# A change to a kernel

A Trainium2 kernel in raw Bass. Each change is traced through the code before it is run; then its result is given, and at the end why.

## The inputs

From the reference program:

~~~python
kernel_name = 'mk_gnn_preln_d2_gnn_r64_2a3422'
~~~

The reference program's inputs, by name, type and shape:

~~~text
x: float32 [100000, 128]
src: int32 [50000]
dst: int32 [50000]
edge_weight: float32 [50000]
L0_gnn_Ws: float32 [3, 128, 128]
L0_gnn_att_src: float32 [3, 128]
L0_gnn_att_dst: float32 [3, 128]
L0_gnn_bias: float32 [3, 128]
L1_gnn_We0: float32 [256, 128]
L1_gnn_be0: float32 [128]
L1_gnn_Wn0: float32 [256, 128]
L1_gnn_bn0: float32 [128]
L1_gnn_We1: float32 [384, 128]
L1_gnn_be1: float32 [128]
L1_gnn_Wn1: float32 [256, 128]
L1_gnn_bn1: float32 [128]
L1_gnn_We2: float32 [384, 128]
L1_gnn_be2: float32 [128]
L1_gnn_Wn2: float32 [256, 128]
L1_gnn_bn2: float32 [128]
~~~

## The kernel

This version passes the check below. Parts that the changes do not touch are left out, as marked.

~~~python
import numpy as np
import concourse.bass as bass
from concourse import mybir
from contextlib import ExitStack
N = 100000
E = 50000
C = 128
P = 128
U = 4
GE = -(-E // (P * U))
EP = GE * P * U
NB = GE * U * 2
BJ = 7
MW = 2
W = C + 8
WM = W // MW
BP = NB // BJ
ROWS = EP + NB + N
NODE0 = EP + NB
GN = N // (P * U)
MG = 4
MU = MG * U
NM = -(-N // (P * MU))
GT = NM * MG
LP = (N - (NM - 1) * P * MU) // MU
TAIL = N - GN * P * U
TP, TU = 80, 2
MAPP, MAPN = 125, 800
UN = 20
# ... lines 30 to 37 stand in the diff
EPS = 1e-5
SLOPE = 0.2
NEWTON = 3
LN_LAG, NSC = 16, 3
LASTS, FIRSTS = range(2)
UE = 6
# ... lines 44 to 61 left out
def pipeline(eng, groups, work, un, base=0):
    low = min(lag for lag, _ in work)
    work = [(lag - low, fn) for lag, fn in work]
# ... lines 65 to 67 left out
    def step(s, i):
        for lag, fn in work:
            g = s - lag
            if i is not None or 0 <= g < groups:
                fn(Turn(i, g + base, un, base))
# ... lines 73 to 79 left out
def unrolled(eng, groups, work, un, longer=()):
    low = min(lag for lag, _ in work)
    for s in range(groups + max(lag for lag, _ in work) - low):
        for lag, fn in work:
            if 0 <= s - lag + low < groups + (LN_LAG if fn in longer else 0):
                fn(Turn(None, s - lag + low, un))
def after(eng, sem, g, back=1):
    if g.i is not None or g.c >= back:
        eng.wait_ge(sem, g.count(1 - back))
def after_dma(eng, sem, g, each=16, since=0):
    if g.i is not None or g.c - since >= g.un:
        eng.wait_ge(sem, g.uses(0, each, since))
def after_dma_of(eng, sems, g, back, each=16, since=0):
# ... lines 93 to 108 left out
def build(nc, x, edges, edge_w, dst_rows, src_lookups, bnd_rows, bnd_cols, bnd_numbers, slot_numbers, node_numbers,
# ... lines 110 to 113 left out
    V, S, T, Q = nc.vector, nc.scalar, nc.tensor, nc.gpsimd
    ds = bass.ds
    NT = GE * U
    def dram(name, shape, dt=f32):
        return nc.dram_tensor(name, shape, dt, kind="Internal").ap()
# ... lines 119 to 128 left out
    far_rows = dram("far_rows", [NT, P])
    tile_fars = dram("tile_fars", [1, NT])
    dots = dram("dots", [2, EP])
    own_scalars = [dram(f"own_scalars{k}", [NT, P]) for k in range(2)]
    decays = dram("decays", [NT, P])
# ... lines 134 to 136 left out
    with ExitStack() as ctx:
# ... lines 138 to 141 left out
        def sem(name):
            in_phase.append(nc.alloc_semaphore(name=name))
            return in_phase[-1]
# ... lines 145 to 149 left out
        def settle(eng):
            if eng.engine not in settled:
                settled[eng.engine] = nc.alloc_semaphore(name=f"settled_{len(settled)}")
            eng.sem_inc(settled[eng.engine], 1)
        def sems(name, n=4):
            return [sem(f"{name}{k}") for k in range(n)]
        banks = [ctx.enter_context(nc.psum_tensor(f"bank{k}", [P, U, P], f32)) for k in range(8)]
# ... lines 157 to 161 left out
        ident = sb("ident", [P, P])
# ... lines 163 to 199 left out
            before = sb("before", [GE, 1], f32, c1)
# ... lines 201 to 415 left out
            return {k: sem(f"{name}_{k}") for k in ("stats", "moments", "var", "root", "rstd", "shift", "done")}
# ... lines 417 to 429 left out
            V.tensor_scalar(t["sc"][0:p, 0, 0:u], t["mv"][0:p, 0:u, 1], EPS, None, ALU.add).then_inc(z["var"], 1)
# ... lines 431 to 437 left out
            V.scalar_tensor_tensor(out=t["sc"][0:p, 3, 0:u], in0=t["mv"][0:p, 0:u, 0], scalar=-1.0,
                                   in1=t["sc"][0:p, 2, 0:u], op0=ALU.mult, op1=ALU.mult).then_inc(z["shift"], 1)
# ... lines 440 to 455 left out
        with ExitStack() as c2:
# ... lines 457 to 488 left out
            with nc.Block() as block:
# ... lines 490 to 498 left out
                        def fn(g):
                            sp.wait_ge(ready, g.count())
                            settle(sp)
                            sp.dma_start(group_of(macro_rows(to, g, first), g), of[g][0:parts(g), :, :])\
                              .then_inc(landed[g.c % 2], 16)
# ... lines 504 to 554 left out
                        def fn(g):
                            p = parts(g)
                            pe.wait_ge(ready, g.count())
                            after(pe, copied, g)
                            for k in range(U):
                                last = T.transpose(bank[:, k, 0:p], of[g][0:p, k, :], ident[0:p, 0:p])
                            last.then_inc(made, 1)
                        return fn
                    def product(m):
                        def fn(g):
                            p = parts(g)
                            pe.wait_ge(d_c0 if m == 0 else d_ad[m - 1], g.count())
                            after_both(pe, c_re[m], g, LAG_P[m] - LAG_ZP[m], d_sg[m])
                            T.matmul(banks[2 + m][:, :, 0:p], lhsT=gat_w[:, m, :], rhs=xT[m][g][:, :, 0:p],
                                     start=True, stop=True).then_inc(d_mm[m], 1)
                        return fn
                    def back(m):
                        def fn(g):
                            p = parts(g)
                            pe.wait_ge(d_ad[m], g.count())
                            after_both(pe, c_rw[m], g, LAG_B[m] - LAG_ZB[m], d_rw[m])
                            for k in range(U):
                                last = T.transpose(banks[5 + m][0:p, k, :], xT[m + 1][g][:, k, 0:p], ident[:, :])
                            last.then_inc(d_tr[m], 1)
                        return fn
                    def zproduct(m):
                        def fn(g):
                            p = parts(g)
                            pe.wait_ge(c_c0 if m == 0 else c_re[m - 1], g.count())
                            after_both(pe, d_sg[m], g, LAG_ZP[m] - LAG_P[m] + 1, c_re[m])
                            T.matmul(banks[2 + m][:, :, 0:p], lhsT=wn[m][:, 0, :], rhs=zT[m][g][:, :, 0:p],
                                     start=True, stop=True).then_inc(c_mm[m], 1)
                        return fn
                    def zback(m):
                        def fn(g):
                            p = parts(g)
                            pe.wait_ge(c_re[m], g.count())
                            after_both(pe, d_rw[m], g, LAG_ZB[m] - LAG_B[m] + 1, c_rw[m])
                            for k in range(U):
                                last = T.transpose(banks[5 + m][0:p, k, :], zT[m + 1][g][:, k, 0:p], ident[:, :])
                            last.then_inc(c_tr[m], 1)
# ... lines 596 to 621 left out
                        def fn(g):
                            p = parts(g)
                            a.wait_ge(made, g.count())
                            after(a, used, g, back)
                            S.activation(to[g][:, :, 0:p], bank[:, :, 0:p], ACT.Copy).then_inc(copied, 1)
                        return fn
                    def gate(m):
                        def fn(g):
                            p = parts(g)
                            a.wait_ge(d_mm[m], g.count())
                            after(a, d_ad[m], g, 2)
                            S.activation(sg[m][g][:, :, 0:p], banks[2 + m][:, :, 0:p], ACT.Sigmoid,
                                         bias=gat_b[:, m:m + 1]).then_inc(d_sg[m], 1)
                        return fn
                    def relu(m):
                        def fn(g):
                            p = parts(g)
                            a.wait_ge(c_mm[m], g.count())
                            if m < 2:
                                after(a, c_mm[m + 1], g, 2)
                            after(a, c_tr[m], g, 2)
                            S.activation(zT[m + 1][g][:, :, 0:p], banks[2 + m][:, :, 0:p], ACT.Relu,
                                         bias=node_b[:, m:m + 1]).then_inc(c_re[m], 1)
# ... lines 645 to 652 left out
                def _(v):
                    n_norm = [0]
                    def step(ins):
                        n_norm[0] += 1
                        ins.then_inc(norm_step, 1)
# ... lines 658 to 714 left out
                        def fn(g):
                            p = parts(g)
                            v.wait_ge(d_sg[m], g.count())
                            after(v, d_tr[m], g, 4 if m < 2 else 2)
                            V.tensor_tensor(xT[m + 1][g][:, :, 0:p], xT[m][g][:, :, 0:p], sg[m][g][:, :, 0:p],
                                            ALU.add).then_inc(d_ad[m], 1)
# ... lines 721 to 737 left out
                        def fn(g):
                            p = parts(g)
                            v.wait_ge(c_tr[m], g.count())
                            stored(g, r_st[2 + m])
                            if m < 2:
                                V.tensor_copy(ro[2 + m][g][0:p, :, :], banks[5 + m][0:p, :, :]).then_inc(c_rw[m], 1)
                            else:
                                V.tensor_tensor(ro[4][g][0:p, :, :], banks[5 + m][0:p, :, :],
                                                group_of(of_macro(mid, g), g), ALU.add).then_inc(c_rw[m], 1)
                        return fn
                    unrolled(v, GT, [(LAG_P[m] + 1, add(m)) for m in range(3)]
                             + [(1, newton), (0, stats(0, xm, x_ld))]
                             + [(LAG_B[0], rows_of(0)), (1, newton), (LAG_B[1], rows_of(1)), (LAG_B[2], rows_of(2))]
                             + [(16, stats(1, mid, None)), (LAG_ZB[0], zrows_of(0)), (1, newton), (LAG_ZB[1], zrows_of(1)),
                                (1, shifts), (LAG_ZB[2], zrows_of(2)), (0, scales)], UN, (scales, newton, shifts))
        end_phase()
# ... lines 754 to 763 stand in the diff
        def of_ring(name, n, shape=(P, U, P), dt=f32, c=None):
            return [sb(f"{name}{k}", list(shape), dt, c) for k in range(n)]
        def group_rows(t, g):
            return t[g * P * U:(g + 1) * P * U, :].rearrange("(p u) c -> p u c", p=P)
        def landed(eng, sem, g, each=16):
            eng.wait_ge(sem[g % len(sem)], (g // len(sem) + 1) * each)
        def left(eng, sem, g, each=16):
            if g >= len(sem):
                landed(eng, sem, g - len(sem), each)
        def all_landed(eng, sem, groups, each=16):
            for g in range(max(0, groups - len(sem)), groups):
                landed(eng, sem, g, each)
        def edges_pass(first_rows, first_gathered):
            ld, stored, ds_ = sems("edges_loaded", ER), sems("own_rows_stored", 8), sems("dots_stored", 4)
            norm_step, shifted, done = (sem(f"edges_norm_{k}") for k in ("step", "shifted", "done"))
# ... lines 779 to 894 left out
                                 .then_inc(first_gathered[g], 16)
# ... lines 896 to 903 stand in the diff
            gx = gathered_before or sems(f"g{l}_gathered", XR)
            looked = sem(f"g{l}_lookups_kept")
            ol, gl, rl_, xl = (sems(f"g{l}_{k}", n) for k, n in (("own_loaded", OR), ("decay_loaded", 4), ("rows_stored", 4),
                                                               ("raw_loaded", XQ)))
            sl, dl = sems(f"g{l}_scalars_loaded", 2), sems(f"g{l}_dots_stored", 2)
            pre_ld, pre_v, pre_p, pre_st, decay_st, far_ld = (sem(f"g{l}_{k}") for k in (
                "own_scalars_loaded", "own_scalar_step", "own_scalars_turned", "own_scalars_stored", "decays_stored",
                "tile_fars_loaded"))
            vb, pb, ab = (sem(f"g{l}_{k}") for k in ("softmax_step", "softmax_turned", "softmax_weights"))
            sdot, scaled, selfed, turned, summed, product, tanh, half, new, joined, back, copied, dotted, dots_out = (
                sem(f"g{l}_{k}") for k in ("source_dots", "scaled", "self_added", "turned", "summed", "product", "tanh", "half",
                                           "new_rows", "rows_joined", "turned_back", "copied", "dotted", "dots_copied"))
            rl, ns = sem(f"g{l}_last_marks_loaded"), sems(f"g{l}_norm_rows_stored", 3)
            norm_step, normed = sem(f"g{l}_norm_step"), sem(f"g{l}_normed")
            n_pre, n_seg, n_norm = [0], [0], [0]
            marks = {}
            with ExitStack() as c2:
# ... lines 921 to 927 left out
                if last_layer:
                    hn = of_ring(f"g{l}_hn", 3, c=c2)
                    marked = sb(f"g{l}_marked", [P, NT], f32, c2)
                    st = of_ring(f"g{l}_st", 2, (P, SG * U, 6), c=c2)
                    ms = of_ring(f"g{l}_ms", 2, (P, 4, SG * U), c=c2)
# ... lines 933 to 939 stand in the diff
                mx, ls = of_ring(f"g{l}_mx", 2, (ST, P + 1), c=c2), of_ring(f"g{l}_ls", 2, (ST, P + 1), c=c2)
# ... lines 941 to 947 stand in the diff
                kn = sb(f"g{l}_kn", [GE, 3, U * P], f32, c2)
                own_d, own_e = sb(f"g{l}_own_d", [GE, U * P], f32, c2), sb(f"g{l}_own_e", [GE, U * P], f32, c2)
# ... lines 950 to 956 stand in the diff
                        def pre(ins):
                            n_pre[0] += 1
                            ins.then_inc(pre_v, 1)
# ... lines 960 to 992 left out
                        def step(ins):
                            n_seg[0] += 1
                            ins.then_inc(vb, 1)
                        def seen():
                            v.wait_ge(vb, n_seg[0])
# ... lines 998 to 1102 stand in the diff
                            landed(v, ol, g)
                            for u in range(U):
# ... lines 1105 to 1108 left out
                        def sum_edges(g):
# ... lines 1110 to 1116 left out
                        def new_rows(g):
# ... lines 1118 to 1125 left out
                            ins.then_inc(norm_step, 1)
# ... lines 1127 to 1144 stand in the diff
                            norm(V.tensor_tensor(f_, t[:, :, 1], t[:, :, 4], ALU.add))
# ... lines 1146 to 1162 left out
                            norm(V.tensor_tensor(y_, y_, mask, ALU.mult))
# ... lines 1164 to 1172 stand in the diff
                            if g == 0:
                                for k in range(2):
                                    sp.dma_start(own_s[:, k, :], dots[k:k + 1, :].rearrange("a (g e) -> (a g) e", g=GE))\
                                      .then_inc(pre_ld, 16)
# ... lines 1177 to 1179 left out
                        def store_own_scalars(g):
                            if g == 0:
                                sp.wait_ge(pre_v, marks["own"])
                                sp.dma_start(own_scalars[0].rearrange("(g u) e -> g (u e)", u=U), own_d[:, :])\
                                  .then_inc(pre_st, 16)
# ... lines 1185 to 1206 stand in the diff
                        def load_own(g):
                            ready(sp, new, g - OR + 1)
                            sp.dma_start(xo[g % OR][:, :, :], group_rows(own_of(l), g)).then_inc(ol[g % OR], 16)
                        def load_raw(g):
                            ready(sp, joined, g - XQ + 1)
                            sp.dma_start(xr[g % XQ][:, :, :], group_rows(raw_rows, g)).then_inc(xl[g % XQ], 16)
                        def store_rows(g):
                            sp.wait_ge(new, g + 1)
                            to = mid_rows if last_layer else tables[l + 1]
                            sp.dma_start(group_rows(to, g), xn[g % XN][:, :, :])\
                              .then_inc(rl_[g % 4], 16)
                        def load_marks(g):
                            if g == 0:
                                sp.dma_start(marked[:, :], last_marks).then_inc(rl, 16)
                        def store_normed(g):
                            sp.wait_ge(normed, g + 1)
                            sp.dma_start(group_rows(tables[LAYERS], g), hn[g % 3][:, :, :]).then_inc(ns[g % 3], 16)
# ... lines 1224 to 1233 stand in the diff
                        else:
                            all_landed(sp, dl, GE)
                    @block.gpsimd
                    def _(q):
                        def gather(g):
                            if g < G0:
                                return
# ... lines 1241 to 1247 stand in the diff
                                q.indirect_dma_start(
                                    out=xs[g % XR][:, u, :], out_offset=None, in_=tables[l],
# ... lines 1250 to 1254 left out
                    def _(pe):
# ... lines 1256 to 1258 left out
                        pe.wait_ge(pre_v, marks["row"])
                        T.transpose(banks[7][0:GE, 0, 0:1], pre_row[:, 2, 1:GE + 1], ident[0:1, 0:1]).then_inc(pre_p, 1)
                        pe.wait_ge(pre_v, marks["own"])
# ... lines 1262 to 1306 stand in the diff
                            for u in range(U):
                                last = T.transpose(banks[g % 2][:, u, :], xw[g % 3][:, u, :], ident[:, :])
                            last.then_inc(turned, 1)
                        def multiply(g):
                            to = banks[2 + g % 2]
# ... lines 1312 to 1319 left out
                        def join_rows(g):
# ... lines 1321 to 1331 left out
                        def turn_back(g):
# ... lines 1333 to 1337 left out
                        def dot(g):
                            pe.wait_ge(copied, g + 1)
# ... lines 1340 to 1353 stand in the diff
                            last.then_inc(scaled, 1)
                        def add_half(g):
# ... lines 1356 to 1358 left out
                        def join(g):
# ... lines 1360 to 1364 left out
                        def gate(g):
                            a.wait_ge(product, g + 1)
                            ready(a, joined if last_layer else new, g - 1)
                            S.activation(th[g % 2][:, :, :], banks[2 + g % 2][:, :, :], ACT.Tanh, scale=0.5).then_inc(tanh, 1)
# ... lines 1369 to 1380 stand in the diff
                            S.activation(nT[g % 2][:, :], flat_banks[4], ACT.Copy).then_inc(copied, 1)
                        def copy_dots(g):
                            a.wait_ge(dotted, g + 1)
# ... lines 1384 to 1400 stand in the diff
            up = l == 1
            last_layer = l == LAYERS - 1
# ... lines 1403 to 1405 left out
            fs, rs, sc = (sems(f"n{l}_{k}", UE) for k in ("feats_stored", "rows_stored", "scattered"))
            ones, src_t, src_c, own_t, own_c, edge, relu, norm, msg, total, node, rows = (sem(f"n{l}_{k}") for k in (
# ... lines 1408 to 1673 left out
    tiles = dst.reshape(-1, P)
    first, last = tiles[:, 0], tiles[:, -1]
    before = np.concatenate([np.full(1, -1, dst.dtype), last[:-1]])
# ... lines 1677 to 1706 left out
def kernel(**inputs):
# ... lines 1708 to 1713 left out
    for name in _RUNS:
        a = laid[name]
        arrays[f"in_{name}_dram"] = a
        args.append(nc.dram_tensor(f"in_{name}_dram", a.shape, _mybir.dt.from_np(a.dtype), kind="ExternalInput").ap())
# ... lines 1718 to 1721 left out
~~~

## The check

Each version is built for the chip and then run in the instruction-level simulator with its race detector on. The run must end, and the outputs must be finite and agree with the reference within bounds. A version can fail by a data race, a semaphore race, a deadlock, NaN or inf, wrong values, a read of memory that it has not written, or a refusal by the build. The simulator fills memory that was never written with NaN and refuses most reads of bytes that still belong to an earlier tile.

## Change 1, to the kernel above

~~~diff
--- before.py
+++ after.py
@@ -30,8 +30,11 @@
 MR = UN // MG
 SG = 7
 FIRST = 32
+SIZES = [[5, 9] + 5 * [14] + [9, 5], [5] + 12 * [7] + [5, 4], [5] + 9 * [9] + [7, 5]]
+QUICK = [GE, 82, GE]
+NORM_SIZES = 13 * [7] + [4, 3]
 ER, ED = 18, 14
-assert W % MW == 0 and C % MW == 0 and WM * (N + 1) < 1 << 24 and MAPP * MAPN == N and TP * TU == TAIL and BP * BJ == NB and BP <= P and (NM - 1) * P * MU + LP * MU == N and LP <= P and GE % SG == 0
+assert W % MW == 0 and C % MW == 0 and WM * (N + 1) < 1 << 24 and MAPP * MAPN == N and TP * TU == TAIL and BP * BJ == NB and BP <= P and (NM - 1) * P * MU + LP * MU == N and LP <= P and GE % SG == 0 and all(sum(n) == GE and min(n) >= 4 for n in SIZES) and sum(NORM_SIZES) == GE
 LAYERS = 3
 SKIP = 1 << 18
 FAR = 1.0e30
@@ -754,10 +757,12 @@
         def own_of(l):
             return own0 if l == 0 else tables[l]
         def flat(groups, work):
-            for s in range(groups + max(lag for lag, _ in work)):
-                for lag, fn in work:
-                    if 0 <= s - lag < groups:
-                        fn(s - lag)
+            work = [([g + lag for g in range(groups)] if isinstance(lag, int) else lag, fn) for lag, fn in work]
+            for s in range(1 + max(steps[-1] for steps, _ in work)):
+                for steps, fn in work:
+                    for g in range(groups):
+                        if steps[g] == s:
+                            fn(g)
         def ready(eng, sem, n):
             if n > 0:
                 eng.wait_ge(sem, n)
@@ -896,8 +901,26 @@
             end_phase()
         def gat_pass(l, rows_before, gathered_before):
             last_layer = l == LAYERS - 1
-            ends = [(S_ + 1) * SG - 1 for S_ in range(GE // SG)]
-            XR, OR = FIRST if l == 0 else 20, 9
+            sizes = SIZES[l]
+            NBL = len(sizes)
+            block_of = [k for k, n in enumerate(sizes) for _ in range(n)]
+            begins = [sum(sizes[:k]) for k in range(NBL + 1)]
+            ends = [b - 1 for b in begins[1:]]
+            SB = max(sizes)
+            norm_of = [k for k, n in enumerate(NORM_SIZES) for _ in range(n)]
+            norm_begins = [sum(NORM_SIZES[:k]) for k in range(len(NORM_SIZES) + 1)]
+            norm_ends = [b - 1 for b in norm_begins[1:]]
+            def step_behind(ready_at, quick):
+                steps, at = [], 0
+                for g in range(GE):
+                    at = max(3 * ready_at(g), at + (2 if g >= quick else 3))
+                    steps.append(-(-at // 3))
+                return steps
+            scale_at = step_behind(lambda g: ends[block_of[g]] + 10, QUICK[l])
+            def later(n):
+                return [s + n for s in scale_at]
+            normal_at = step_behind(lambda g: scale_at[norm_ends[norm_of[g]]] + 9, GE)
+            XR, OR = FIRST if l == 0 else SB + 13, 12 if l == 1 else 9
             G0 = len(rows_before)
             XN = SG + 5 if last_layer else 4
             XQ = 6
@@ -933,7 +956,11 @@
                 nT = None if last_layer else of_ring(f"g{l}_nT", 2, (C, U * P), c=c2)
                 dt = None if last_layer else of_ring(f"g{l}_dt", 2, (2, U * P), c=c2)
                 junk = of_ring(f"g{l}_junk", 2, c=c2)
-                ST = SG * U
+                ST = SB * U
+                def rows(s):
+                    return sizes[s] * U
+                def tiles(s):
+                    return slice(begins[s] * U, begins[s + 1] * U)
                 zz = of_ring(f"g{l}_zz", 2, (P, ST), c=c2)
                 sc, ee = of_ring(f"g{l}_sc", 2, (ST, 2, P), c=c2), of_ring(f"g{l}_ee", 2, (ST, 3, P), c=c2)
                 ev, ex = of_ring(f"g{l}_ev", 2, (ST, 3, P), c=c2), of_ring(f"g{l}_ex", 2, (ST, 3, P), c=c2)
@@ -941,7 +968,7 @@
                 t0, t1, pr, inv, gm = (of_ring(f"g{l}_{k}", 2, (ST, P), c=c2) for k in ("t0", "t1", "pr", "inv", "gm"))
                 mc, lc = sb(f"g{l}_mc", [1, NT + 1], f32, c2), sb(f"g{l}_lc", [1, NT + 1], f32, c2)
                 pc = of_ring(f"g{l}_pc", 2, (1, ST), c=c2)
-                cols = of_ring(f"g{l}_cols", 2, (P, 2, ST), c=c2)
+                cols = of_ring(f"g{l}_cols", 3, (P, 2, ST), c=c2)
                 zeros = sb(f"g{l}_zeros", [ST, P], f32, c2)
                 tf = sb(f"g{l}_tf", [1, NT], f32, c2)
                 own_s = sb(f"g{l}_own_s", [GE, 2, U * P], f32, c2)
@@ -950,7 +977,8 @@
                 kept_all = sb(f"g{l}_kept_all", [GE, U * P], f32, c2)
                 pre_row, pre_col = sb(f"g{l}_pre_row", [1, 3, GE + 1], f32, c2), sb(f"g{l}_pre_col", [GE, 1], f32, c2)
                 def column(g, k, u):
-                    return cols[g // SG % 2][:, k, g % SG * U + u:g % SG * U + u + 1]
+                    i = (g - begins[block_of[g]]) * U + u
+                    return cols[block_of[g] % 3][:, k, i:i + 1]
                 with nc.Block() as block:
                     @block.vector
                     def _(v):
@@ -998,105 +1026,112 @@
                         def logits(g):
                             if g not in ends:
                                 return
-                            s, k = g // SG, g // SG % 2
+                            s, k = block_of[g], block_of[g] % 2
                             v.wait_ge(pb, 6 * s + 1)
                             landed(v, sl, s, 48)
-                            step(V.tensor_tensor(t0[k][:, :], banks[6][0:ST, 0, :], sc[k][:, 0, :], ALU.add))
+                            n = rows(s)
+                            step(V.tensor_tensor(t0[k][0:n, :], banks[6][0:n, 0, :], sc[k][0:n, 0, :], ALU.add))
                             seen()
-                            step(V.scalar_tensor_tensor(out=ee[k][:, 1, :], in0=t0[k][:, :], scalar=SLOPE, in1=t0[k][:, :],
+                            step(V.scalar_tensor_tensor(out=ee[k][0:n, 1, :], in0=t0[k][0:n, :], scalar=SLOPE, in1=t0[k][0:n, :],
                                                         op0=ALU.mult, op1=ALU.max))
                             seen()
-                            step(V.tensor_tensor(t1[k][:, :], ee[k][:, 1, :], ee[k][:, 2, :], ALU.max))
+                            step(V.tensor_tensor(t1[k][0:n, :], ee[k][0:n, 1, :], ee[k][0:n, 2, :], ALU.max))
                             seen()
-                            step(V.tensor_tensor_scan(mx[k][:, 1:P + 1], sc[k][:, 1, :], t1[k][:, :], -FAR, ALU.add, ALU.max))
+                            step(V.tensor_tensor_scan(mx[k][0:n, 1:P + 1], sc[k][0:n, 1, :], t1[k][0:n, :], -FAR, ALU.add, ALU.max))
                             marks["max", s] = n_seg[0]
                         def max_carry(g):
                             if g not in ends:
                                 return
-                            s = g // SG
+                            s = block_of[g]
                             v.wait_ge(pb, 6 * s + 2)
                             if s == 0:
                                 pre_seen()
                                 v.wait_ge(far_ld, 16)
-                            step(V.tensor_tensor_scan(mc[:, s * ST + 1:(s + 1) * ST + 1], tf[:, s * ST:(s + 1) * ST],
-                                                      banks[6][0:1, 1, 0:ST], mc[:, s * ST:s * ST + 1], ALU.add, ALU.max))
+                            t = tiles(s)
+                            step(V.tensor_tensor_scan(mc[:, t.start + 1:t.stop + 1], tf[:, t], banks[6][0:1, 1, 0:rows(s)],
+                                                      mc[:, t.start:t.start + 1], ALU.add, ALU.max))
                             marks["max_carry", s] = n_seg[0]
                         def arguments(g):
                             if g not in ends:
                                 return
-                            s, k = g // SG, g // SG % 2
+                            s, k = block_of[g], block_of[g] % 2
                             v.wait_ge(pb, 6 * s + 3)
                             ready(v, ab, s - 1)
-                            step(V.tensor_copy(mx[k][:, 0:1], banks[6][0:ST, 2, 0:1]))
+                            n = rows(s)
+                            step(V.tensor_copy(mx[k][0:n, 0:1], banks[6][0:n, 2, 0:1]))
                             seen()
-                            step(V.tensor_tensor_scan(mx[k][:, 1:P + 1], sc[k][:, 1, :], t1[k][:, :], mx[k][:, 0:1],
+                            step(V.tensor_tensor_scan(mx[k][0:n, 1:P + 1], sc[k][0:n, 1, :], t1[k][0:n, :], mx[k][0:n, 0:1],
                                                       ALU.add, ALU.max))
                             seen()
-                            step(V.tensor_tensor(ee[k][:, 0, :], mx[k][:, 0:P], sc[k][:, 1, :], ALU.add))
+                            step(V.tensor_tensor(ee[k][0:n, 0, :], mx[k][0:n, 0:P], sc[k][0:n, 1, :], ALU.add))
                             seen()
-                            step(V.tensor_tensor(ev[k][:, :, :], ee[k][:, :, :],
-                                                 mx[k][:, 1:P + 1].unsqueeze(1).broadcast_to([ST, 3, P]), ALU.subtract))
+                            step(V.tensor_tensor(ev[k][0:n, :, :], ee[k][0:n, :, :],
+                                                 mx[k][0:n, 1:P + 1].unsqueeze(1).broadcast_to([n, 3, P]), ALU.subtract))
                             marks["arguments", s] = n_seg[0]
                         def sums(g):
                             if g not in ends:
                                 return
-                            s, k = g // SG, g // SG % 2
+                            s, k = block_of[g], block_of[g] % 2
                             v.wait_ge(ab, s + 1)
-                            step(V.tensor_tensor(t0[k][:, :], ex[k][:, 1, :], ex[k][:, 2, :], ALU.add))
-                            step(V.tensor_tensor_scan(pr[k][:, :], ex[k][:, 0, :], zeros[:, :], 1.0, ALU.mult, ALU.add))
+                            n = rows(s)
+                            step(V.tensor_tensor(t0[k][0:n, :], ex[k][0:n, 1, :], ex[k][0:n, 2, :], ALU.add))
+                            step(V.tensor_tensor_scan(pr[k][0:n, :], ex[k][0:n, 0, :], zeros[0:n, :], 1.0, ALU.mult, ALU.add))
                             seen()
-                            step(V.tensor_tensor_scan(ls[k][:, 1:P + 1], ex[k][:, 0, :], t0[k][:, :], 0.0, ALU.mult, ALU.add))
+                            step(V.tensor_tensor_scan(ls[k][0:n, 1:P + 1], ex[k][0:n, 0, :], t0[k][0:n, :], 0.0, ALU.mult, ALU.add))
                             marks["sums", s] = n_seg[0]
                         def sum_carry(g):
                             if g not in ends:
                                 return
-                            s, k = g // SG, g // SG % 2
+                            s, k = block_of[g], block_of[g] % 2
                             v.wait_ge(pb, 6 * s + 4)
-                            step(V.tensor_copy(pc[k][:, :], banks[6][0:1, 3, 64:64 + ST]))
+                            n, t = rows(s), tiles(s)
+                            step(V.tensor_copy(pc[k][:, 0:n], banks[6][0:1, 3, 64:64 + n]))
                             seen()
-                            step(V.tensor_tensor_scan(lc[:, s * ST + 1:(s + 1) * ST + 1], pc[k][:, :], banks[6][0:1, 3, 0:ST],
-                                                      lc[:, s * ST:s * ST + 1], ALU.mult, ALU.add))
+                            step(V.tensor_tensor_scan(lc[:, t.start + 1:t.stop + 1], pc[k][:, 0:n], banks[6][0:1, 3, 0:n],
+                                                      lc[:, t.start:t.start + 1], ALU.mult, ALU.add))
                             marks["sum_carry", s] = n_seg[0]
                         def shares(g):
                             if g not in ends:
                                 return
-                            s, k = g // SG, g // SG % 2
+                            s, k = block_of[g], block_of[g] % 2
                             v.wait_ge(pb, 6 * s + 5)
                             ready(v, decay_st, 16 * (s - 1))
-                            step(V.tensor_copy(ls[k][:, 0:1], banks[6][0:ST, 2, 64:65]))
+                            n = rows(s)
+                            step(V.tensor_copy(ls[k][0:n, 0:1], banks[6][0:n, 2, 64:65]))
                             seen()
-                            step(V.tensor_tensor_scan(ls[k][:, 1:P + 1], ex[k][:, 0, :], t0[k][:, :], ls[k][:, 0:1],
+                            step(V.tensor_tensor_scan(ls[k][0:n, 1:P + 1], ex[k][0:n, 0, :], t0[k][0:n, :], ls[k][0:n, 0:1],
                                                       ALU.mult, ALU.add))
                             seen()
-                            step(V.reciprocal(inv[k][:, :], ls[k][:, 1:P + 1]))
+                            step(V.reciprocal(inv[k][0:n, :], ls[k][0:n, 1:P + 1]))
                             seen()
-                            step(V.tensor_tensor(ex[k][:, 1:3, :], ex[k][:, 1:3, :],
-                                                 inv[k][:, :].unsqueeze(1).broadcast_to([ST, 2, P]), ALU.mult))
+                            step(V.tensor_tensor(ex[k][0:n, 1:3, :], ex[k][0:n, 1:3, :],
+                                                 inv[k][0:n, :].unsqueeze(1).broadcast_to([n, 2, P]), ALU.mult))
                             marks["shares", s] = n_seg[0]
-                            step(V.tensor_tensor(gm[k][:, :], ls[k][:, 0:P], inv[k][:, :], ALU.mult))
+                            step(V.tensor_tensor(gm[k][0:n, :], ls[k][0:n, 0:P], inv[k][0:n, :], ALU.mult))
                             seen()
-                            step(V.tensor_tensor(gm[k][:, :], gm[k][:, :], ex[k][:, 0, :], ALU.mult))
+                            step(V.tensor_tensor(gm[k][0:n, :], gm[k][0:n, :], ex[k][0:n, 0, :], ALU.mult))
                             marks["decays", s] = n_seg[0]
                         def columns(g):
                             if g not in ends:
                                 return
-                            s, k = g // SG, g // SG % 2
+                            s, k = block_of[g], block_of[g] % 2
                             v.wait_ge(pb, 6 * s + 6)
-                            ready(v, scaled, SG * (s - 1))
-                            ready(v, selfed, SG * (s - 1))
-                            step(V.tensor_copy(cols[k][:, :, :], banks[7][:, 0:2, 0:ST]))
+                            ready(v, scaled, begins[max(0, s - 2)])
+                            ready(v, selfed, begins[max(0, s - 2)])
+                            step(V.tensor_copy(cols[s % 3][:, :, 0:rows(s)], banks[7][:, 0:2, 0:rows(s)]))
                             marks["columns", s] = n_seg[0]
                         def source_dots(g):
                             landed(v, gx, g, 16 * U)
-                            ready(v, pb, 6 * (g // SG - 2) + 1)
+                            s = block_of[g]
+                            ready(v, pb, 6 * (s - 2) + 1)
                             ready(v, sdot, g - 1)
                             if l == 0:
                                 V.tensor_copy(look[:, g * U:(g + 1) * U, :], xs[g % XR][:, :, C:C + MW]).then_inc(looked, 1)
                             for u in range(U):
-                                i = g % SG * U + u
+                                i = (g - begins[s]) * U + u
                                 last = V.tensor_tensor_reduce(out=junk[g % 2][:, u, :], in0=xs[g % XR][:, u, 0:C], in1=v_src[:, l, :],
                                                               scale=1.0, scalar=0.0, op0=ALU.mult, op1=ALU.add,
-                                                              accum_out=zz[g // SG % 2][:, i:i + 1])
+                                                              accum_out=zz[s % 2][:, i:i + 1])
                             last.then_inc(sdot, 1)
                         def add_self(g):
                             v.wait_ge(scaled, g + 1)
@@ -1127,18 +1162,19 @@
                         def norm_seen():
                             v.wait_ge(norm_step, n_norm[0])
                         def stats(g):
-                            s, i = g // SG, g % SG * U
+                            s, i = norm_of[g], (g - norm_begins[norm_of[g]]) * U
                             v.wait_ge(new, g + 1)
                             for u in range(U):
                                 norm(V.bn_stats(st[s % 2][:, i + u, :], xn[g % XN][:, u, :]))
                         def scales(g):
-                            if g not in ends:
-                                return
-                            s = g // SG
-                            t, (a_, b_, y_, f_) = st[s % 2], (ms[s % 2][:, k, :] for k in range(4))
-                            mask = marked[:, s * ST:(s + 1) * ST]
+                            if g not in norm_ends:
+                                return
+                            s = norm_of[g]
+                            n = NORM_SIZES[s] * U
+                            t, (a_, b_, y_, f_) = st[s % 2][:, 0:n, :], (ms[s % 2][:, k, 0:n] for k in range(4))
+                            mask = marked[:, norm_begins[s] * U:norm_begins[s + 1] * U]
                             v.wait_ge(rl, 16)
-                            ready(v, normed, SG * (s - 1))
+                            ready(v, normed, norm_begins[max(0, s - 1)])
                             norm_seen()
                             norm(V.tensor_tensor(a_, t[:, :, 1], t[:, :, 4], ALU.subtract))
                             norm(V.tensor_tensor(b_, t[:, :, 2], t[:, :, 5], ALU.add))
@@ -1164,9 +1200,9 @@
                             norm_seen()
                             norm(V.scalar_tensor_tensor(out=f_, in0=f_, scalar=-0.5, in1=y_, op0=ALU.mult, op1=ALU.mult))
                             marks["scales", s] = n_norm[0]
-                        flat(GE, [(6, logits), (7, arguments), (8, sum_carry), (9, columns), (5, source_dots), (17, add_self),
-                                  (6, max_carry), (7, sums), (8, shares), (19, sum_edges)]
-                             + ([(24, stats), (24, scales)] if last_layer else [(22, new_rows)]))
+                        flat(GE, [(6, logits), (7, arguments), (8, sum_carry), (9, columns), (5, source_dots), (later(1), add_self),
+                                  (6, max_carry), (7, sums), (8, shares), (later(3), sum_edges)]
+                             + ([(later(8), stats), (later(8), scales)] if last_layer else [(later(6), new_rows)]))
                     @block.sync
                     def _(sp):
                         def load_own_scalars(g):
@@ -1185,22 +1221,22 @@
                                 sp.dma_start(own_scalars[1].rearrange("(g u) e -> g (u e)", u=U), own_e[:, :])\
                                   .then_inc(pre_st, 16)
                         def load_scalars(g):
-                            if g % SG:
-                                return
-                            s = g // SG
+                            if g not in begins:
+                                return
+                            s, n = block_of[g], rows(block_of[g])
                             sp.wait_ge(pre_st, 32)
                             ready(sp, ab, s - 1)
-                            for to, of in ((sc[s % 2][:, 0, :], own_scalars[0]), (ee[s % 2][:, 2, :], own_scalars[1]),
-                                           (sc[s % 2][:, 1, :], far_rows)):
-                                sp.dma_start(to, of[s * ST:(s + 1) * ST, :]).then_inc(sl[s % 2], 16)
+                            for to, of in ((sc[s % 2][0:n, 0, :], own_scalars[0]), (ee[s % 2][0:n, 2, :], own_scalars[1]),
+                                           (sc[s % 2][0:n, 1, :], far_rows)):
+                                sp.dma_start(to, of[tiles(s), :]).then_inc(sl[s % 2], 16)
                         def store_decays(g):
                             if g not in ends:
                                 return
-                            s = g // SG
+                            s = block_of[g]
                             sp.wait_ge(vb, marks["decays", s])
-                            sp.dma_start(decays[s * ST:(s + 1) * ST, :], gm[s % 2][:, :]).then_inc(decay_st, 16)
+                            sp.dma_start(decays[tiles(s), :], gm[s % 2][0:rows(s), :]).then_inc(decay_st, 16)
                         def load_decays(g):
-                            sp.wait_ge(decay_st, 16 * (g // SG + 1))
+                            sp.wait_ge(decay_st, 16 * (block_of[g] + 1))
                             ready(sp, summed, g - 3)
                             sp.dma_start(gb[g % 4][:, :], decays[g * U:(g + 1) * U, :].rearrange("(a u) e -> a (u e)", a=1)
                                          .broadcast_to([P, U * P])).then_inc(gl[g % 4], 16)
@@ -1224,10 +1260,11 @@
                         def store_dots(g):
                             sp.wait_ge(dots_out, g + 1)
                             sp.dma_start(dots[:, g * P * U:(g + 1) * P * U], dt[g % 2][:, :]).then_inc(dl[g % 2], 16)
-                        flat(GE, [(0, load_own_scalars), (6, store_own_scalars), (8, load_scalars),
-                                  (9, store_decays), (17, load_decays), (15, load_own)]
-                             + ([(17, load_raw), (20, load_marks), (24, store_rows), (32, store_normed)] if last_layer
-                                else [(23, store_rows), (25, store_dots)]))
+                        flat(GE, [(0, load_own_scalars), (6, store_own_scalars), (7, load_scalars),
+                                  (9, store_decays), (later(1), load_decays), (later(-1), load_own)]
+                             + ([(later(1), load_raw), (later(4), load_marks), (later(8), store_rows),
+                                 ([n + 1 for n in normal_at], store_normed)] if last_layer
+                                else [(later(7), store_rows), (later(9), store_dots)]))
                         all_landed(sp, rl_, GE)
                         if last_layer:
                             all_landed(sp, ns, GE)
@@ -1241,7 +1278,7 @@
                             ready(q, scaled, g - XR + 1)
                             if l == 0:
                                 ready(q, looked, g - XR + 1)
-                            elif g == SG + 3:
+                            elif g == sizes[0] + 3:
                                 q.wait_ge(vb, marks["columns", 0])
                             for u in range(U):
                                 t = g * U + u
@@ -1262,45 +1299,48 @@
                         def dots_to_rows(g):
                             if g not in ends:
                                 return
-                            s = g // SG
+                            s = block_of[g]
                             pe.wait_ge(sdot, g + 1)
                             if s:
                                 pe.wait_ge(vb, marks["shares", s - 1])
-                            T.transpose(banks[6][0:ST, 0, :], zz[s % 2][:, :], ident[:, :]).then_inc(pb, 1)
+                            T.transpose(banks[6][0:rows(s), 0, :], zz[s % 2][:, 0:rows(s)], ident[:, :]).then_inc(pb, 1)
                         def max_to_row(g):
                             if g not in ends:
                                 return
-                            s, k = g // SG, g // SG % 2
+                            s, k = block_of[g], block_of[g] % 2
                             pe.wait_ge(vb, marks["max", s])
-                            T.transpose(banks[6][0:1, 1, 0:ST], mx[k][:, P:P + 1], ident[0:ST, 0:ST]).then_inc(pb, 1)
+                            n = rows(s)
+                            T.transpose(banks[6][0:1, 1, 0:n], mx[k][0:n, P:P + 1], ident[0:n, 0:n]).then_inc(pb, 1)
                         def max_to_column(g):
                             if g not in ends:
                                 return
-                            s, k = g // SG, g // SG % 2
+                            s, k = block_of[g], block_of[g] % 2
                             pe.wait_ge(vb, marks["max_carry", s])
-                            T.transpose(banks[6][0:ST, 2, 0:1], mc[:, s * ST:(s + 1) * ST], ident[0:1, 0:1]).then_inc(pb, 1)
+                            T.transpose(banks[6][0:rows(s), 2, 0:1], mc[:, tiles(s)], ident[0:1, 0:1]).then_inc(pb, 1)
                         def sums_to_row(g):
                             if g not in ends:
                                 return
-                            s, k = g // SG, g // SG % 2
+                            s, k = block_of[g], block_of[g] % 2
                             pe.wait_ge(vb, marks["sums", s])
-                            T.transpose(banks[6][0:1, 3, 0:ST], ls[k][:, P:P + 1], ident[0:ST, 0:ST])
-                            T.transpose(banks[6][0:1, 3, 64:64 + ST], pr[k][:, P - 1:P], ident[0:ST, 0:ST]).then_inc(pb, 1)
+                            n = rows(s)
+                            T.transpose(banks[6][0:1, 3, 0:n], ls[k][0:n, P:P + 1], ident[0:n, 0:n])
+                            T.transpose(banks[6][0:1, 3, 64:64 + n], pr[k][0:n, P - 1:P], ident[0:n, 0:n]).then_inc(pb, 1)
                         def sums_to_column(g):
                             if g not in ends:
                                 return
-                            s, k = g // SG, g // SG % 2
+                            s, k = block_of[g], block_of[g] % 2
                             pe.wait_ge(vb, marks["sum_carry", s])
-                            T.transpose(banks[6][0:ST, 2, 64:65], lc[:, s * ST:(s + 1) * ST], ident[0:1, 0:1]).then_inc(pb, 1)
+                            T.transpose(banks[6][0:rows(s), 2, 64:65], lc[:, tiles(s)], ident[0:1, 0:1]).then_inc(pb, 1)
                         def to_columns(g):
                             if g not in ends:
                                 return
-                            s, k = g // SG, g // SG % 2
+                            s, k = block_of[g], block_of[g] % 2
                             pe.wait_ge(vb, marks["shares", s])
                             if s:
                                 pe.wait_ge(vb, marks["columns", s - 1])
-                            T.transpose(banks[7][:, 0, 0:ST], ex[k][:, 1, :], ident[0:ST, 0:ST])
-                            T.transpose(banks[7][:, 1, 0:ST], ex[k][:, 2, :], ident[0:ST, 0:ST]).then_inc(pb, 1)
+                            n = rows(s)
+                            T.transpose(banks[7][:, 0, 0:n], ex[k][0:n, 1, :], ident[0:n, 0:n])
+                            T.transpose(banks[7][:, 1, 0:n], ex[k][0:n, 2, :], ident[0:n, 0:n]).then_inc(pb, 1)
                         def turn(g):
                             pe.wait_ge(selfed, g + 1)
                             ready(pe, summed, g - 1)
@@ -1340,14 +1380,14 @@
                             ready(pe, dots_out, g)
                             T.matmul(flat_banks[5][0:2, :], lhsT=v_own[:, l + 1, :], rhs=nT[g % 2][:, :],
                                      start=True, stop=True).then_inc(dotted, 1)
-                        flat(GE, [(6, max_to_row), (8, sums_to_column), (18, turn), (20, multiply)]
+                        flat(GE, [(6, max_to_row), (8, sums_to_column), (later(2), turn), (later(4), multiply)]
                              + [(5, dots_to_rows), (6, max_to_column), (7, sums_to_row), (8, to_columns)]
-                             + ([(22, join_rows)] if last_layer else [(23, turn_back), (24, dot)]))
+                             + ([(later(6), join_rows)] if last_layer else [(later(7), turn_back), (later(8), dot)]))
                     @block.scalar
                     def _(a):
                         def scale(g):
-                            if g % SG == 0:
-                                a.wait_ge(vb, marks["columns", g // SG])
+                            if g in begins:
+                                a.wait_ge(vb, marks["columns", block_of[g]])
                             ready(a, turned, g - 2)
                             for u in range(U):
                                 last = S.activation(xw[g % 3][:, u, :], xs[g % XR][:, u, 0:C], ACT.Copy, scale=column(g, 0, u))
@@ -1369,12 +1409,13 @@
                         def weights(g):
                             if g not in ends:
                                 return
-                            s, k = g // SG, g // SG % 2
+                            s, k = block_of[g], block_of[g] % 2
                             a.wait_ge(vb, marks["arguments", s])
                             if s > 1:
                                 a.wait_ge(vb, marks["decays", s - 2])
                                 a.wait_ge(pb, 6 * (s - 1))
-                            S.activation(ex[k][:, :, :], ev[k][:, :, :], ACT.Exp).then_inc(ab, 1)
+                            n = rows(s)
+                            S.activation(ex[k][0:n, :, :], ev[k][0:n, :, :], ACT.Exp).then_inc(ab, 1)
                         def copy_back(g):
                             a.wait_ge(back, g + 1)
                             ready(a, dotted, g - 1)
@@ -1384,17 +1425,18 @@
                             left(a, dl, g)
                             S.activation(dt[g % 2][:, :], flat_banks[5][0:2, :], ACT.Copy).then_inc(dots_out, 1)
                         def normalise(g):
-                            s = g // SG
-                            if g % SG == 0:
+                            s = norm_of[g]
+                            if g in norm_begins:
                                 a.wait_ge(norm_step, marks["scales", s])
                             left(a, ns, g)
                             for u in range(U):
-                                i = g % SG * U + u
+                                i = (g - norm_begins[s]) * U + u
                                 last = S.activation(hn[g % 3][:, u, :], xn[g % XN][:, u, :], ACT.Relu,
                                                     bias=ms[s % 2][:, 3, i:i + 1], scale=ms[s % 2][:, 2, i:i + 1])
                             last.then_inc(normed, 1)
-                        flat(GE, [(7, weights), (16, scale)] + ([(23, join)] if last_layer else [(20, add_half)]) + [(21, gate)]
-                             + ([(31, normalise)] if last_layer else [(23, copy_back), (24, copy_dots)]))
+                        flat(GE, [(7, weights), (scale_at, scale)] + ([(later(7), join)] if last_layer else [(later(4), add_half)])
+                             + [(later(5), gate)]
+                             + ([(normal_at, normalise)] if last_layer else [(later(7), copy_back), (later(8), copy_dots)]))
             end_phase()
         def net_pass(l):
             L = LAYERS + l
~~~

### Trace

1. The diff, hunk by hunk.
- Constants: `SIZES`, `QUICK`, `NORM_SIZES`, new asserts.
- `flat`: per-group step lists; several groups may share a step.
- `gat_pass` head: `block_of`, `begins`, `ends`, `scale_at`, `normal_at`, `XR`, `OR`.
- Buffers: `ST = SB * U`, `rows`, `tiles`; `cols` gets 3 slots; `column` re-indexed.
- Vector softmax: operands cut to `0:n` rows, banks 6 and 7; waits on `pb`, `ab`, `decay_st`, `scaled`, `selfed`.
- Vector norm: `st`, `ms`, `marked` indexed by norm blocks.
- Vector, SP, PE and Scalar orders use `later(n)`; `load_scalars` moves from 8 to 7.
- SP: `sl`, `decay_st`, `gl`. Pool: the one wait moves to `sizes[0] + 3`. PE: transposes of n rows. Scalar: `weights`, `normalise`.

2. Sizes. GE = ceil(50000/512) = 98. Layer 0 is 5+9+70+9+5 = 98, layer 1 is 5+84+5+4 = 98, layer 2 is 5+81+7+5 = 98, norm is 91+4+3 = 98. The asserts hold. ST is 56, 28 and 36. `banks[6][0:1, 3, 64:64 + n]` reaches 120 of 128 and does not meet columns 0:56. All partition starts are 0 and at most 56 rows are used, so these operands stay inside their tiles.

3. Is the count `6 * s + k` on `pb` still the PE order? Block s issues at e+5, e+6, e+6, e+7, e+8, e+8. The next block's first issue is at e+4+5 = e+9 at the earliest, because every size is at least 4. The numbering closes.

4. Do unwritten rows get read? `sc`, `ee`, `ev`, `ex`, `mx`, `ls`, `pr`, `zz`, `cols` are written and read over `0:n` or its columns. `source_dots` fills columns `(g - begins[s]) * U + u`, 0 to n-1, and `dots_to_rows` reads `0:rows(s)`. `mc` and `lc` carry from `t.start` as before. This closes.

5. Three slots of `cols`: block s overwrites block s-3. `ready(v, scaled, begins[max(0, s - 2)])` covers every group of blocks up to s-3, and `selfed` the same. Closed.

6. Scalars: `load_scalars` is at b+7, after `store_own_scalars` at 6. For block 0 it precedes logits at 10. `ready(sp, ab, s - 1)` means the weights of block s-2, after `arguments` has read `sc` and `ee`. Closed.

7. Gather ring. The scale lag grows in layer 0: `scale_at[0]` = 14, [5] = 23, [14] = 37, then one step each, so [70] = 93, [83] = 106. For g = 84, `ends` gives 92+10 = 102, but the previous step forces 107. The lag is 23. `source_dots(g)` at g+5 needs scale(g-32), at most at g-9. Layer 1: lag 16, XR 20. Layer 2: lag 18, XR 22. Pool's wait at g = 8 needs columns 0 at step 13, and `columns` precedes `source_dots(8)` at 13. No cycle.

8. Doubled steps, layer 1 from g = 82: 98, 99, 100, 100, 101, 102, 102, 103, 104, 105, 105, 106, 107, 108, 109, 109. `scale(g)` needs turn(g-3): three groups gain at least 2 steps, so the producer is never later. `turn` needs sum_edges(g-2), a gain of at least 1. `gate` needs new(g-2), same. `copy_back(88)` at 109 needs dot(86) at 109, which needs copy_dots(85) at 108; no loop. `load_own` with OR = 12 needs new(g-12): needed gain 7, the slope gives 8. The waits in `sum_edges` and `multiply` are left out. At step 104 turn(88), sum_edges(86) and multiply(84) meet, and whether `sum_edges` needs the product two back is not printed, so this remains open.

9. `decay_st` is one semaphore for all decay stores. Writer: `sp.dma_start(decays[tiles(s), :], ...).then_inc(decay_st, 16)` at ends[s]+9. Readers: `sp.wait_ge(decay_st, 16 * (block_of[g] + 1))` at scale_at[g]+1, and `ready(v, decay_st, 16 * (s - 1))`. Is store s always awaited before store s+1 is issued? Before the change: store s at e+9, first load of block s at e+11, store s+1 at e+16. Yes.

10. The same for the new steps in layer 0. Block 0: load at 15, store 1 at 13+9 = 22. Block 1: load at 24, store 2 at 36. Block 6: load(70) at 94, store 7 at 92+9 = 101. Block 7: load(84) at 107+1 = 108, but store 8 is at 97+9 = 106. SP therefore issues store 8 before it waits for 128.

11. Does anything else wait for store 7 before store 8 goes out? SP between steps 101 and 106 runs `load_decays` only for groups of block 6, which wait for 16*7 = 112. Store 8 waits `vb` for decays 8; before it, `shares` of block 8 waits for 16*(8-1) = 112, stores 0 to 6 only. The other SP waits are on `new`, `summed`, `dots_out` and concern other groups. So stores 7 and 8 may both be in flight, and `decay_st` >= 128 can be met by increments of either. The Trainium skill (DMA page) says that two DMAs in flight sharing one semaphore let such a wait pass early, and that completion is not FIFO per issuing engine. `load_decays(84)` could then read decay rows of block 7 that have not landed.

12. Other layers. Layer 1: load(82) at 99 against store 13 at 102; load(89) at 104 against store 14 at 106. Layer 2: load(77) at 96 against store 10 at 101; load(86) at 105 against store 11 at 106. All keep the order, so only the tail of layer 0 breaks it.

13. Norm blocks: `st` and `ms` hold 28 columns for at most 7 groups. `ready(v, normed, norm_begins[max(0, s - 1)])` covers block s-2 for `ms`. For XN = 12, the longest wait is from the first row of a block of 7 to its normalise; the omitted part of `new_rows` holds the guard, so no verdict rests here.

14. Weighing: the shared `decay_st` in layer 0, blocks 7 and 8, is certain from the printed issue order and belongs to the first layer. The layer 1 question rests on unseen lines. A semaphore race report on the wait for 128 is forecast, with early decay rows as its consequence.

Verdict before the run: it fails with a semaphore race (chance of passing: 15 in 100).

### Result

The version failed with a semaphore race.

~~~text
SemaphoreRace: SP (I-47286) waits for semaphore $165 g0_decays_stored >= 128, which can be met by SP (I-47219) (incremented it to 128) and also by SP (I-47266) (incremented it to 144): on hardware the wait may pass after either.
~~~

## Trying a fix

Steps 10 and 11 found this: I-47219 is likely store 7 (to 128), I-47266 store 8 (to 144), and I-47286 the wait of `load_decays(84)` on $165. A repair must order each decay store behind the previous one's landing; `store_decays` is the only writer, so one wait there suffices.

~~~diff
--- before.py
+++ after.py
@@ -1235,4 +1235,5 @@
                             s = block_of[g]
                             sp.wait_ge(vb, marks["decays", s])
+                            ready(sp, decay_st, 16 * s)
                             sp.dma_start(decays[tiles(s), :], gm[s % 2][0:rows(s), :]).then_inc(decay_st, 16)
                         def load_decays(g):
~~~

Store s now goes out only once `decay_st` has reached 16 * s, so its increments come after all that any wait for a lower count needs. The awaited store stands earlier in SP's own order, so no cycle arises, and no semaphore or space is added. What remains is a fault that this one hid, such as the layer 1 tail of step 8, whose waits are partly left out. Chance of passing: 82 in 100.

The patched version passed the check.

The run confirms that waiting for 16 * s before each decay store removes the reported race, and that no deadlock follows in the simulator; the patched version was not run on a chip. It cures the fault. By the step counts, the new wait binds only at store 8 of layer 0, where it gives up the overlap with store 7. The "must" in the try above is too strict: a separate semaphore per store in flight, with the waits on `decay_st` changed to match, would also remove the race and would keep that overlap.

## Why change 1 failed

The rule comes from the message, and the Trainium skill's DMA page agrees: DMAs in flight that share a semaphore can let a wait pass early. Before the change, blocks of 7 and lag 17 protected these lines: first load at e + 11, next store at e + 16. By the page's rule for k, the 20-row store 8 uses 10 engines, so SP posts 6 increments at once. On a chip, `load_decays(84)` could read decay rows of block 7 that have not landed (not run).

The trace in hindsight. Steps 9 to 11 decided it; their 101, 106, 108, 112 and 128 recount correctly. Step 12 also recounts.

Step 13 is false where it says "the omitted part of `new_rows` holds the guard": XN = 12 belongs to the last layer, where `flat` takes `stats` and `scales`, and `new_rows` only otherwise. That guess about left-out lines bore no weight.

Step 8 left layer 1's doubled steps open, on left-out waits. The patched version keeps them, so the simulator met no deadlock there; the patched version was not run on a chip.

To carry over. When a change makes block sizes or lags uneven, compute for each semaphore shared by successive DMAs whether the wait for DMA s still comes before DMA s+1 is issued, or DMA s+1 is held until DMA s has landed. Either order is enough. Look especially at short tail blocks after long ones.
